# Causal masking in the attention stage: row maxima, exponentiated scores, and their constants and semaphores

A Trainium2 kernel in raw Bass, reviewed for correctness before it was run.

## The reference

~~~python
import numpy as np
import jax
import jax.numpy as jnp
def _softmax(x, axis=-1):
    return jax.nn.softmax(x, axis=axis)
def _gelu(x):
    return jax.nn.gelu(x, approximate=True)
def _silu(x):
    return jax.nn.silu(x)
def _sigmoid(x):
    return jax.nn.sigmoid(x)
def _layernorm(x, axis=-1, eps=1e-05):
    m = jnp.mean(x, axis=axis, keepdims=True)
    v = jnp.var(x, axis=axis, keepdims=True)
    return (x - m) / jnp.sqrt(v + eps)
def _scatter_add(tgt, idx, src, axis=0):
    return tgt.at[idx].add(src)
def _segment_sum(src, seg, n):
    return jax.ops.segment_sum(src, seg, n)
kernel_name = 'mk_seq_postln_d1_jaxref_r4_69a562'
def setup_inputs(seed: int=0):
    np.random.seed(seed)
    _w = jnp.asarray
    def _L0_attn_setup():
        import jax, jax.numpy as jnp
        import numpy as np
        B, L, D = (2, 512, 256)
        H, HD = (16, 64)
        LD = 64
        key = jax.random.key(seed)
        ks = jax.random.split(key, 6)
        s = lambda fan_in: 1.0 / np.sqrt(fan_in)
        x_bld = jax.random.normal(ks[0], (B, L, D), dtype=jnp.float32)
        Wq = jax.random.normal(ks[1], (D, H, HD), dtype=jnp.float32) * s(D)
        Wkv_down = jax.random.normal(ks[2], (D, LD), dtype=jnp.float32) * s(D)
        Wk_up = jax.random.normal(ks[3], (LD, H, HD), dtype=jnp.float32) * s(LD)
        Wv_up = jax.random.normal(ks[4], (LD, H, HD), dtype=jnp.float32) * s(LD)
        Wout = jax.random.normal(ks[5], (H, HD, D), dtype=jnp.float32) * s(H * HD)
        return {'x_bld': x_bld, 'Wq': Wq, 'Wkv_down': Wkv_down, 'Wk_up': Wk_up, 'Wv_up': Wv_up, 'Wout': Wout}
    _L0_attn_in = _L0_attn_setup()
    def _L0_ffn_setup():
        import math
        import jax, jax.numpy as jnp
        import numpy as np
        CAPACITY_FACTOR = 1.25
        key = jax.random.key(seed)
        ks = jax.random.split(key, 5)
        B, S, H, F, E = (4, 1024, 256, 256, 32)
        scale_in = 1.0 / math.sqrt(H)
        scale_mid = 1.0 / math.sqrt(F)
        return {'x': jax.random.normal(ks[0], (B, S, H), dtype=jnp.float32), 'w_router': jax.random.normal(ks[1], (H, E), dtype=jnp.float32) * scale_in, 'w_gate': jax.random.normal(ks[2], (E, H, F), dtype=jnp.float32) * scale_in, 'w_up': jax.random.normal(ks[3], (E, H, F), dtype=jnp.float32) * scale_in, 'w_down': jax.random.normal(ks[4], (E, F, H), dtype=jnp.float32) * scale_mid}
    _L0_ffn_in = _L0_ffn_setup()
    _d = {'L0_attn_x_bld': _L0_attn_in['x_bld'], 'L0_attn_Wq': _L0_attn_in['Wq'], 'L0_attn_Wkv_down': _L0_attn_in['Wkv_down'], 'L0_attn_Wk_up': _L0_attn_in['Wk_up'], 'L0_attn_Wv_up': _L0_attn_in['Wv_up'], 'L0_attn_Wout': _L0_attn_in['Wout'], 'L0_ffn_w_router': _L0_ffn_in['w_router'], 'L0_ffn_w_gate': _L0_ffn_in['w_gate'], 'L0_ffn_w_up': _L0_ffn_in['w_up'], 'L0_ffn_w_down': _L0_ffn_in['w_down']}
    _x0 = _d['L0_attn_x_bld']
    _d['L0_attn_x_bld'] = jax.random.normal(jax.random.fold_in(jax.random.key(seed), 1), (8, 1024, 256), dtype=_x0.dtype)
    del _x0
    return _d
def reference(L0_attn_x_bld, L0_attn_Wq, L0_attn_Wkv_down, L0_attn_Wk_up, L0_attn_Wv_up, L0_attn_Wout, L0_ffn_w_router, L0_ffn_w_gate, L0_ffn_w_up, L0_ffn_w_down):
    def _L0_attn_ref(x_bld, Wq, Wkv_down, Wk_up, Wv_up, Wout):
        import jax, jax.numpy as jnp
        import numpy as np
        B, L, D = (2, 512, 256)
        H, HD = (16, 64)
        LD = 64
        q_blhd = jnp.einsum('bld,dhk->blhk', x_bld, Wq)
        latent_bll = jnp.einsum('bld,dc->blc', x_bld, Wkv_down)
        k_blhd = jnp.einsum('blc,chk->blhk', latent_bll, Wk_up)
        v_blhd = jnp.einsum('blc,chk->blhk', latent_bll, Wv_up)
        attn = jnp.einsum('bqhd,bkhd->bhqk', q_blhd, k_blhd) / jnp.sqrt(jnp.asarray(HD, dtype=x_bld.dtype))
        l = x_bld.shape[1]
        mask = (jnp.arange(l)[None, :] <= jnp.arange(l)[:, None])[None, None]
        neg_inf = jnp.finfo(attn.dtype).min
        attn = jax.nn.softmax(jnp.where(mask, attn, neg_inf), axis=-1)
        y_blhd = jnp.einsum('bhqk,bkhd->bqhd', attn, v_blhd)
        return jnp.einsum('bqhd,hdo->bqo', y_blhd, Wout)
    def _L0_ffn_ref(x, w_router, w_gate, w_up, w_down):
        import math
        import jax, jax.numpy as jnp
        import numpy as np
        CAPACITY_FACTOR = 1.25
        B, S, H = x.shape
        E = w_gate.shape[0]
        T = B * S
        C = int(math.ceil(CAPACITY_FACTOR * T / E))
        xt = x.reshape(T, H)
        logits = xt @ w_router
        probs = jax.nn.softmax(logits, axis=-1)
        top1 = jnp.argmax(probs, axis=-1)
        gate = jnp.take_along_axis(probs, top1[:, None], axis=1)[:, 0]
        onehot = jax.nn.one_hot(top1, E, dtype=jnp.int32)
        pos = jnp.cumsum(onehot, axis=0)[jnp.arange(T), top1] - 1
        accepted = pos < C
        slot = jnp.where(accepted, top1 * C + pos, E * C)
        buf = jnp.zeros((E * C + 1, H), dtype=x.dtype).at[slot].set(xt)
        buf = buf[:E * C].reshape(E, C, H)
        g = jnp.einsum('ech,ehf->ecf', buf, w_gate)
        u = jnp.einsum('ech,ehf->ecf', buf, w_up)
        y = jnp.einsum('ecf,efh->ech', jax.nn.silu(g) * u, w_down)
        out_tok = y.reshape(E * C, H)[jnp.clip(slot, 0, E * C - 1)]
        out_tok = jnp.where(accepted[:, None], out_tok * gate[:, None], 0.0)
        return (xt + out_tok).reshape(B, S, H)
    x = L0_attn_x_bld
    x = _layernorm(x + _L0_attn_ref(x, L0_attn_Wq, L0_attn_Wkv_down, L0_attn_Wk_up, L0_attn_Wv_up, L0_attn_Wout), axis=-1)
    x = _layernorm(x + _L0_ffn_ref(x, L0_ffn_w_router, L0_ffn_w_gate, L0_ffn_w_up, L0_ffn_w_down), axis=-1)
    return x
_drawn_inputs = setup_inputs
def setup_inputs(seed=0):
    import zlib
    import numpy as np
    out = dict(_drawn_inputs(seed))
    spreads = {}
    factors = {}
    for name, (base, spread) in spreads.items():
        noise = np.random.default_rng([zlib.crc32(name.encode()), seed]).standard_normal(out[name].shape)
        drawn = base * np.exp(spread * noise) if base else spread * noise
        out[name] = jnp.asarray(drawn.astype(out[name].dtype))
    for name, factor in factors.items():
        out[name] = (out[name] * factor).astype(out[name].dtype)
    return out
~~~

## The kernel before

This version passed the check below.

Parts that the change does not touch are left out, as marked.

~~~python
import math
from contextlib import ExitStack
import numpy as np
import concourse.bass as bass
from concourse import mybir
ALU = mybir.AluOpType
ACT = mybir.ActivationFunctionType
AX = mybir.AxisListType
F32 = mybir.dt.float32
F32R = mybir.dt.float32r
BF16 = mybir.dt.bfloat16
I32 = mybir.dt.int32
P = 128
BANK = 512
EPS = 1e-5
MASKED = -1e30
FAR = 2.0 ** 22
def build_layer(nc, x, Wq, Wkv, Wk_up, Wv_up, Wout, w_router, w_gate, w_up, w_down, out):
    B, L, D = x.shape
    _, H, HD = Wq.shape
    LD = Wkv.shape[1]
    E, _, F = w_gate.shape
    T = B * L
    C = int(math.ceil(1.25 * T / E))
    NT = L // P
    NPAIR = H // 2
    KD = D // P
    KF = F // P
    HPB = BANK // P
    assert HD == 64 and LD == 64 and KD == 2 and KF == 2 and NT == 8 and D == 256 and C <= BANK
    SLOTS = E * C
    W = D + 2
    GATE, TOKEN = D, D + 1
    BLOCKS = [(r, min(P, C - r)) for r in range(0, C, P)]
    NB = len(BLOCKS)
    AHEAD = 8
    assert E % AHEAD == 0
    PAIRS = B * NPAIR
    NSLOT = 12
    SLOT = [(0, j) for j in range(HPB)] + [(1, j) for j in range(NT)]
    first_query = lambda t: P * max(0, SLOT[t][1] - HPB * SLOT[t][0])
    on_diagonal = lambda t: SLOT[t][1] >= HPB * SLOT[t][0]
    UNITS = ([(h, i, 0) for i in range(HPB) for h in range(2)]
             + [(h, i, k) for i in range(HPB, NT) for h in range(2) for k in range(2)])
    NU = len(UNITS)
    UNITS_AT = [range(2 * t, 2 * t + 2) for t in range(NSLOT)]
    assert NU == 2 * NSLOT
    NPROBS = 6
    NHEADS = NPAIR + 1
    NADD = 11
    ADDS_OF = [2, 2, 3, 4, 5, 5, 6, 7, 8, 9, 10, 11]
    slots_x = nc.dram_tensor("slots_x", [SLOTS, W], F32, kind="Internal").ap()
    x_tiles = x.rearrange("b (t p) d -> b p t d", p=P)
    out_tiles = out.rearrange("b (t p) d -> b p t d", p=P)
    out_rows = out.rearrange("b l d -> (b l) d")
    with ExitStack() as ctx:
        def sb(name, shape, dt=F32, stack=ctx):
            return stack.enter_context(nc.sbuf_tensor(name, shape, dt))
        def sem(name):
            return ctx.enter_context(nc.semaphore(name))
        turned_ps = [ctx.enter_context(nc.psum_tensor(f"turned_ps{i}", [P, 2, BANK], F32)) for i in range(2)]
        row_ps = [ctx.enter_context(nc.psum_tensor(f"row_ps{i}", [P, BANK], F32)) for i in range(2)]
        value_ps = ctx.enter_context(nc.psum_tensor("value_ps", [P, BANK], F32))
        misc_ps = ctx.enter_context(nc.psum_tensor("misc_ps", [P, BANK], F32))
        ident = sb("ident", [P, P])
        stat6 = sb("stat6", [P, 16, 6])
        mean_var = sb("mean_var", [P, 16, 2])
        var_eps = sb("var_eps", [P, 16])
        rstd = sb("rstd", [P, 16])
        minus_half = sb("minus_half", [P, 16])
        attn = ExitStack()
        ident_bf = sb("ident_bf", [P, P], BF16, attn)
        future_bf = sb("future_bf", [P, P], BF16, attn)
        past_bf = sb("past_bf", [P, P], BF16, attn)
        before_bf = sb("before_bf", [P, P], BF16, attn)
        ones_bf = sb("ones_bf", [P, P], BF16, attn)
        ones_f = sb("ones_f", [P, LD], F32, attn)
        expert_m = sb("expert_m", [P, E], F32, attn)
        expert_i = sb("expert_i", [P, E], I32, attn)
        x_in = [sb(f"x_in{i}", [P, NT, D], F32, attn) for i in range(2)]
        xT_hi = sb("xT_hi", [P, KD, L], F32R, attn)
        xT_lo = sb("xT_lo", [P, KD, L], F32R, attn)
        lat_hi = [sb(f"lat_hi{i}", [P, L], F32R, attn) for i in range(2)]
        lat_lo = [sb(f"lat_lo{i}", [LD + 1, L], F32R, attn) for i in range(2)]
        lat_keys = [sb(f"lat_keys{i}", [P, NT, LD], F32, attn) for i in range(2)]
        fold_hi = sb("fold_hi", [P, KD, NPAIR * P], F32R, attn)
        fold_lo = sb("fold_lo", [P, KD, NPAIR * P], F32R, attn)
        fold_v = sb("fold_v", [P, NPAIR, D], F32, attn)
        q_hl = [sb(f"q_hl{i}", [P, 2, L], F32R, attn) for i in range(2)]
        q_max = sb("q_max", [LD + 1, 2, 2, BANK], F32R, attn)
        probs = sb("probs", [P, NPROBS, 2, BANK], F32, attn)
# ... lines 92 to 129 left out
        ZR = 2
# ... lines 131 to 141 left out
        tail.close()
        const_ready = sem("const_ready")
        w_loaded = sem("w_loaded")
        zeroed = sem("zeroed")
# ... lines 146 to 150 left out
        wkv_split = sem("wkv_split")
        fold_hi_done = sem("fold_hi_done")
        xT_hi_done = sem("xT_hi_done")
        lat_hi_done = sem("lat_hi_done")
        lat_full_done = sem("lat_full_done")
        q_hi_done = sem("q_hi_done")
        rows_full = sem("rows_full")
        max_done = sem("max_done")
        max_combined = sem("max_combined")
        q_max_loaded = [sem(f"q_max_loaded{c}") for c in range(2)]
        turned_full = sem("turned_full")
        exp_done = sem("exp_done")
        values_done = sem("values_done")
        value_free = sem("value_free")
        added = sem("added")
        sums_turned = sem("sums_turned")
        inverse_done = sem("inverse_done")
        inverse_rows = sem("inverse_rows")
        normalised = sem("normalised")
        dve_step = sem("dve_step")
        var_ready = sem("var_ready")
        rstd_ready = sem("rstd_ready")
        x1_ready = sem("x1_ready")
        alone_step = sem("alone_step")
        alone_scale = sem("alone_scale")
        alone_ready = sem("alone_ready")
        alone_stored = sem("alone_stored")
        logit_ready = sem("logit_ready")
        gate_exp = sem("gate_exp")
        onehot_ready = sem("onehot_ready")
        routed = sem("routed")
# ... lines 182 to 194 left out
        FIRST_USES = ([("wqT", c) for c in range(4)] + [("wkT", 0), ("wvT", 0)]
# ... lines 196 to 199 left out
        FIRST = {u: i for i, u in enumerate(FIRST_USES)}
        first_bank = lambda n: turned_ps[n // 2 % 2][:, n % 2, :]
        EARLY, LATE = {}, {}
        for gp in range(PAIRS):
            b, p = divmod(gp, NPAIR)
            late = {t: [] for t in range(NSLOT)}
            late[0].append(("maxT", gp, 1))
            if gp + 1 < PAIRS:
# ... lines 208 to 212 left out
            if gp + 2 < PAIRS:
                late[9 if p == NPAIR - 2 else 8].append(("q", gp + 2, 0))
            if b and p == 0:
                for i in range(NT):
# ... lines 217 to 232 left out
        LAST = B - 1
        ENDING = ([("sums", PAIRS - 1, 1)] + [("proj", LAST, i) for i in range(NT)]
                  + [("x1T", LAST, hf, kd) for hf in range(2) for kd in range(KD)] + [("logits", LAST), ("pos", LAST)])
        MISC_USES = [("maxT", 0, 0)]
# ... lines 237 to 240 left out
        MISC = {u: i for i, u in enumerate(MISC_USES)}
# ... lines 242 to 258 left out
        NCONST = 18
        block = ctx.enter_context(nc.Block())
        @block.sync
        def _(sp):
# ... lines 263 to 269 left out
            for b in range(2):
                sp.dma_start(x_in[b][:, :, :], x_tiles[b]).then_inc(x_loaded[b], 16)
            sp.wait_ge(const_ready, 2)
            zero_view = slots_x.rearrange("(n r p) w -> n p r w", r=ZR, p=P)
            for n in range(zero_view.shape[0]):
                sp.dma_start(zero_view[n], zero_rows).then_inc(zeroed, 16)
            def load_q_max(gp, c):
                cols = slice(c * BANK, (c + 1) * BANK)
                sp.wait_ge(q_hi_done, 2 * gp + c + 1)
                for h in range(2):
                    sp.dma_start(q_max[0:LD, c, h, :].bitcast(F32), q_hl[gp % 2][h * LD:(h + 1) * LD, h, cols].bitcast(F32)
                                 ).then_inc(q_max_loaded[c], 16)
                wait_emptied(sp, ("maxT", gp, c))
# ... lines 283 to 285 left out
            for gp in range(PAIRS):
                b, p = divmod(gp, NPAIR)
                if gp:
                    sp.wait_ge(turned_full, NSLOT * gp)
                load_q_max(gp, 1)
                if gp + 1 < PAIRS:
                    sp.wait_ge(turned_full, NSLOT * gp + HPB)
                    load_q_max(gp + 1, 0)
                if b and p == 2:
# ... lines 295 to 311 left out
                    sp.dma_start(ex_x[0:nr, k, n, :], slots_x[e * C + r0:e * C + r0 + nr, :]).then_inc(ex_loaded[k], 16)
            for e in range(E):
                if e >= AHEAD:
                    sp.wait_ge(ex_sent[e % 4], 16 * NB * ((e - AHEAD) // 4 + 1))
                load_expert(e)
            for k in range(4):
                sp.wait_ge(ex_sent[k], 16 * NB * (E // 4))
        @block.gpsimd
        def _(pool):
            nc.gpsimd.memset(zero_rows[:, :, 0:TOKEN], 0.0).then_inc(const_ready, 1)
            nc.gpsimd.memset(zero_rows[:, :, TOKEN:W].bitcast(I32), int(FAR)).then_inc(const_ready, 1)
            nc.gpsimd.memset(mean_var[:, :, :], 0.0).then_inc(const_ready, 1)
            nc.gpsimd.iota(token_i[:, :], [[P, NT]], base=0, channel_multiplier=1).then_inc(const_ready, 1)
            nc.gpsimd.memset(earlier[:, :, :], 0.0).then_inc(const_ready, 1)
            nc.gpsimd.memset(ident[:, :], 0.0).then_inc(const_ready, 1)
            nc.gpsimd.memset(future_bf[:, :], 0.0).then_inc(const_ready, 1)
            nc.gpsimd.memset(past_bf[:, :], 0.0).then_inc(const_ready, 1)
            nc.gpsimd.memset(before_bf[:, :], 1.0).then_inc(const_ready, 1)
            nc.gpsimd.memset(ones_bf[:, :], 1.0).then_inc(const_ready, 1)
            nc.gpsimd.memset(minus_half[:, :], -0.5).then_inc(const_ready, 1)
            nc.gpsimd.iota(expert_i[:, :], [[1, E]], base=-E, channel_multiplier=0).then_inc(const_ready, 1)
            pool.wait_ge(const_ready, 12)
            nc.gpsimd.affine_select(out=ident[:, :], in_=ident[:, :], pattern=[[-1, P]], compare_op=ALU.not_equal,
                                    fill=1.0, base=0, channel_multiplier=1).then_inc(const_ready, 1)
            nc.gpsimd.affine_select(out=future_bf[:, :], in_=future_bf[:, :], pattern=[[-1, P]], compare_op=ALU.is_ge,
                                    fill=MASKED, base=0, channel_multiplier=1).then_inc(const_ready, 1)
            nc.gpsimd.affine_select(out=past_bf[:, :], in_=past_bf[:, :], pattern=[[1, P]], compare_op=ALU.is_ge,
                                    fill=MASKED, base=0, channel_multiplier=-1).then_inc(const_ready, 1)
            nc.gpsimd.affine_select(out=before_bf[:, :], in_=before_bf[:, :], pattern=[[1, P]], compare_op=ALU.is_gt,
                                    fill=0.0, base=0, channel_multiplier=-1).then_inc(const_ready, 1)
            nc.gpsimd.tensor_copy(expert_m[:, :], expert_i[:, :]).then_inc(const_ready, 1)
            nc.gpsimd.tensor_copy(token_f[:, :], token_i[:, :]).then_inc(const_ready, 1)
            nc.gpsimd.memset(ones_f[:, :], 1.0)
            pool.wait_ge(const_ready, NCONST)
            nc.gpsimd.tensor_copy(ident_bf[:, :], ident[:, :]).then_inc(const_ready, 1)
            pool.wait_ge(w_loaded, 16 * 7)
            nc.gpsimd.tensor_copy(wkv_hi[:, :, :], wkv2[:, :, :]).then_inc(wkv_split, 1)
            pool.wait_ge(wkv_split, 1)
            nc.gpsimd.tensor_tensor(wkv_lo[:, :, :], wkv2[:, :, :], wkv_hi[:, :, :].bitcast(F32), ALU.subtract
                                    ).then_inc(wkv_split, 1)
            pool.wait_ge(zeroed, 16 * (SLOTS // (ZR * P)))
            def add_probs(gp, t):
                c, j = SLOT[t]
                n = gp * NSLOT + t
                now = probs[:, n % NPROBS]
                q0 = first_query(t)
                pool.wait_ge(exp_done, n + 1)
                if c == 0 and j == 0:
                    if gp:
                        pool.wait_ge(misc_full, MISC["sums", gp - 1, 0] + 1)
                    nc.gpsimd.tensor_copy(sums[0][:, :, 0:P], now[:, :, 0:P]).then_inc(added, 1)
                elif j == 1:
                    if c == 1 and gp:
                        pool.wait_ge(misc_full, MISC["sums", gp - 1, 1] + 1)
                    before = probs[:, (n - 1) % NPROBS]
                    nc.gpsimd.tensor_tensor(sums[c][:, :, q0:BANK], before[:, :, q0:BANK], now[:, :, q0:BANK], ALU.add
                                            ).then_inc(added, 1)
                elif j > 1:
                    pool.wait_ge(added, gp * NADD + ADDS_OF[t] - 1)
                    nc.gpsimd.tensor_tensor(sums[c][:, :, q0:BANK], sums[c][:, :, q0:BANK], now[:, :, q0:BANK], ALU.add
                                            ).then_inc(added, 1)
            def divide(gp, c):
                dst = headsT[:, gp % NHEADS, c * BANK:(c + 1) * BANK]
                pool.wait_ge(value_free, 2 * gp + c + 1)
                pool.wait_ge(inverse_rows, 2 * gp + c + 1)
                nc.gpsimd.tensor_tensor(dst, dst, rinv_rows[c][:, :], ALU.mult).then_inc(normalised, 1)
            def roots(b, hf):
                tiles = slice(hf * HPB, (hf + 1) * HPB)
                pool.wait_ge(var_ready, b * 2 + hf + 1)
                nc.gpsimd.tensor_tensor(rstd[:, tiles], var_eps[:, tiles], minus_half[:, tiles], ALU.pow
                                        ).then_inc(rstd_ready, 1)
                pool.wait_ge(rstd_ready, b * 2 + hf + 1)
                nc.gpsimd.tensor_tensor(alone[:, 0, tiles], rstd[:, tiles], rstd[:, tiles], ALU.mult
                                        ).then_inc(alone_step, 1)
                pool.wait_ge(alone_step, b * 6 + hf * 3 + 1)
                nc.gpsimd.tensor_tensor(alone[:, 0, tiles], alone[:, 0, tiles], mean_var[:, tiles, 1], ALU.mult
                                        ).then_inc(alone_step, 1)
                pool.wait_ge(alone_step, b * 6 + hf * 3 + 2)
                nc.gpsimd.tensor_scalar(alone[:, 1, tiles], alone[:, 0, tiles], EPS / 4, None, ALU.add
                                        ).then_inc(alone_step, 1)
                pool.wait_ge(alone_step, b * 6 + hf * 3 + 3)
                nc.gpsimd.tensor_tensor(alone[:, 2, tiles], alone[:, 1, tiles], minus_half[:, tiles], ALU.pow
                                        ).then_inc(alone_scale, 1)
            def send(b, i):
                pool.wait_ge(send_ready, b + 1)
                nc.gpsimd.indirect_dma_start(
                    out=slots_x, out_offset=bass.IndirectOffsetOnAxis(ap=send_idx[:, i:i + 1], axis=0),
                    in_=x1[:, i, :], in_offset=None, bounds_check=SLOTS - 1, oob_is_err=False).then_inc(sent, 16)
            for gp in range(PAIRS):
                b, p = divmod(gp, NPAIR)
                for t in range(NSLOT):
                    add_probs(gp, t)
                    if gp and t == 4:
# ... lines 405 to 414 left out
            for i in range(NT):
                send(LAST, i)
            pool.wait_ge(sent, 16 * NT * B)
            pool.wait_ge(alone_stored, 16 * B)
            def root(e):
                part = slice(e % 4 * NB, (e % 4 + 1) * NB)
                pool.wait_ge(var_ready, 2 * B + e + 1)
                nc.gpsimd.tensor_tensor(rstd[:, part], var_eps[:, part], minus_half[:, part], ALU.pow
                                        ).then_inc(rstd_ready, 1)
                pool.wait_ge(rstd_ready, 2 * B + e + 1)
                nc.gpsimd.tensor_tensor(shift[:, part], neg_mean[:, part], rstd[:, part], ALU.mult
                                        ).then_inc(shift_ready, 1)
            def send_back(e):
                pool.wait_ge(ex_o_ready, e + 1)
                for n, (r0, nr) in enumerate(BLOCKS):
                    nc.gpsimd.indirect_dma_start(
# ... lines 431 to 442 left out
        def _(pe):
# ... lines 444 to 452 left out
            def full_of(use):
                return first_full if use in FIRST else misc_full
            pe.wait_ge(const_ready, NCONST + 1)
            pe.wait_ge(w_loaded, 16 * 7)
            for c in range(4):
# ... lines 458 to 480 left out
            for h in range(2):
                rows = slice(h * HD, (h + 1) * HD)
                for c in range(4):
                    bank = take(("V", h, c))
                    for j in (2 * c, 2 * c + 1):
                        mm = nc.tensor.matmul(bank[rows, (j % 2) * D:(j % 2 + 1) * D], wvT[rows, j * LD:(j + 1) * LD],
                                              wout_in[rows, j, :], start=True, stop=True)
                    mm.then_inc(first_full, 1)
            def product(bank, w_hi, w_lo, hf):
                passes = [(w, x, kd) for w, x in ((w_hi, xT_hi), (w_lo, xT_hi), (w_hi, xT_lo)) for kd in range(KD)]
                for n, (w, x, kd) in enumerate(passes):
                    mm = nc.tensor.matmul(bank, w[:, kd, :], x[:, kd, hf * BANK:(hf + 1) * BANK],
                                          start=(n == 0), stop=(n == len(passes) - 1))
                return mm
            def turn_x(b, c):
# ... lines 496 to 499 left out
                for k in range(HPB):
                    mm = nc.tensor.transpose(bank[:, k * P:(k + 1) * P], x_in[b % 2][:, t0 + k, kd * P:(kd + 1) * P],
                                             ident[:, :])
                mm.then_inc(full_of(use), 1)
# ... lines 504 to 509 left out
            def turn_latents(b):
# ... lines 511 to 513 left out
                for j in range(NT):
                    mm = nc.tensor.transpose(bank[:, j * LD:(j + 1) * LD], lat_full[:, j * P:(j + 1) * P], ident[0:LD, 0:LD])
                mm.then_inc(full_of(use), 1)
            def project_q(gp, hf):
# ... lines 518 to 522 left out
                bank = take(use)
                w = slice(p * P, (p + 1) * P)
                product(bank, fold_hi[:, :, w], fold_lo[:, :, w], hf).then_inc(full_of(use), 1)
            def row_scores(gp, u):
                h, i, k = UNITS[u]
                n = gp * NU + u
                b = gp // NPAIR
                if u in (0, 2 * HPB):
                    wait_emptied(pe, ("q", gp, u // (2 * HPB)))
                    if gp % NPAIR == 0:
                        wait_emptied(pe, ("lat", b, u // (2 * HPB)))
                if n >= 2:
                    pe.wait_ge(max_done, n - 1)
                k0, k1 = k * BANK, min((i + 1) * P, (k + 1) * BANK)
                dst = row_ps[n % 2]
                last = k1 == (i + 1) * P
                mm = nc.tensor.matmul(dst[:, 0:k1 - k0], q_hl[gp % 2][:, h, i * P:(i + 1) * P], lat_hi[b % 2][:, k0:k1],
                                      start=True, stop=not last)
                if last:
                    mm = nc.tensor.matmul(dst[:, k1 - k0 - P:k1 - k0], ident_bf[:, :], future_bf[:, :], start=False, stop=True)
                mm.then_inc(rows_full, 1)
            def turn_max(gp, c):
                use = ("maxT", gp, c)
                bank = take(use)
                if c == 0:
                    pe.wait_ge(max_done, gp * NU + 2 * HPB)
                else:
                    pe.wait_ge(max_combined, gp + 1)
                nc.tensor.transpose(bank[0:NT, 0:P], neg_max[c][:, :], ident[:, :]).then_inc(misc_full, 1)
            def turned_scores(gp, t):
                n = gp * NSLOT + t
                c, j = SLOT[t]
                b = gp // NPAIR
                if n >= 2:
                    pe.wait_ge(exp_done, n - 1)
                q0 = first_query(t)
                keys = slice(j * P, (j + 1) * P)
                cols = slice(c * BANK + q0, (c + 1) * BANK)
                for h in range(2):
                    dst = turned_ps[n % 2][:, h, q0:BANK]
                    nc.tensor.matmul(dst, lat_hi[b % 2][:, keys], q_hl[gp % 2][:, h, cols], start=True, stop=False)
                    if on_diagonal(t):
                        nc.tensor.matmul(turned_ps[n % 2][:, h, q0:q0 + P], ident_bf[:, :], past_bf[:, :],
                                         start=False, stop=False)
                    if h == 0 and j == 0:
                        pe.wait_ge(q_max_loaded[c], 48 * (gp + 1))
                    mm = nc.tensor.matmul(dst, lat_lo[b % 2][:, keys], q_max[:, c, h, q0:BANK], start=False, stop=True)
                mm.then_inc(turned_full, 1)
            def values(n0):
                for n in (n0, n0 + 1):
                    gp, t = divmod(n, NSLOT)
                    c, j = SLOT[t]
                    b = gp // NPAIR
                    if j == 0:
                        if 2 * gp + c:
                            pe.wait_ge(value_free, 2 * gp + c)
                        if gp % NPAIR == 0 and c == 0:
                            wait_emptied(pe, ("keys", b))
                    if n == n0:
                        pe.wait_ge(exp_done, n0 + 2)
                    q0 = first_query(t)
                    for h in range(2):
                        mm = nc.tensor.matmul(value_ps[h * LD:(h + 1) * LD, q0:BANK], lat_keys[b % 2][:, j, :],
                                              probs[:, n % NPROBS, h, q0:BANK], start=(j == 0),
                                              stop=(j == HPB * (c + 1) - 1))
                mm.then_inc(values_done, 1)
            def total(gp, c):
                bank = take(("sums", gp, c))
                pe.wait_ge(added, gp * NADD + (HPB if c == 0 else NADD))
                for h in range(2):
                    mm = nc.tensor.matmul(bank[h * LD:(h + 1) * LD, :], ones_f[:, :], sums[c][:, h, :], start=True, stop=True)
                mm.then_inc(misc_full, 1)
            def project_out(b, i):
                bank = take(("proj", b, i))
                if i % HPB == 0:
                    pe.wait_ge(normalised, 2 * (NPAIR * (b + 1) - 1) + i // HPB + 1)
                for j in range(NPAIR):
                    mm = nc.tensor.matmul(bank[:, 0:D], headsT[:, (NPAIR * b + j) % NHEADS, i * P:(i + 1) * P], fold_v[:, j, :],
                                          start=(j == 0), stop=(j == NPAIR - 1))
                mm.then_inc(misc_full, 1)
            def turn_x1(b, hf, kd):
                bank = take(("x1T", b, hf, kd))
                pe.wait_ge(x1_ready, b * 2 + hf + 1)
                for k in range(HPB):
                    mm = nc.tensor.transpose(bank[:, k * P:(k + 1) * P], x1[:, hf * HPB + k, kd * P:(kd + 1) * P], ident[:, :])
                mm.then_inc(misc_full, 1)
            def route(b):
                bank = take(("logits", b))
                for i in range(NT):
                    for kd in range(KD):
                        mm = nc.tensor.matmul(bank[:, i * E:(i + 1) * E], x1T[:, kd, i * P:(i + 1) * P],
                                              wr[:, kd, :], start=(kd == 0), stop=(kd == KD - 1))
                mm.then_inc(misc_full, 1)
            def count(b):
                bank = take(("pos", b))
                pe.wait_ge(onehot_ready, b + 1)
                nc.tensor.matmul(bank[:, 0:NT * E], before_bf[:, :], onehot[:, :, :].rearrange("p t e -> p (t e)"),
                                 start=True, stop=False)
                for d in range(1, NT):
                    nc.tensor.matmul(bank[:, d * E:NT * E], ones_bf[:, :],
                                     onehot[:, 0:NT - d, :].rearrange("p t e -> p (t e)"), start=False, stop=False)
                nc.tensor.matmul(bank[:, 0:NT * E], ones_bf[:, :], earlier[:, :, :].rearrange("p t e -> p (t e)"),
                                 start=False, stop=True).then_inc(misc_full, 1)
            STAGES = {"xT": turn_x, "lat": make_latents, "keys": turn_latents, "q": project_q, "maxT": turn_max,
                      "sums": total, "proj": project_out, "x1T": turn_x1, "logits": route, "pos": count}
# ... lines 628 to 702 left out
        def _(act):
            for name, dst in (("wkT", wkT), ("wvT", wvT)):
                use = (name, 0)
                bank = wait_full(act, use)
                nc.scalar.copy(dst, bank).then_inc(free_of(use), 1)
            for h in range(2):
                for kd in range(KD):
# ... lines 710 to 723 left out
            def high_latents(b, hf):
                cols = slice(hf * BANK, (hf + 1) * BANK)
                bank = wait_full(act, ("lat", b, hf))
                nc.scalar.copy(lat_hi[b % 2][:, cols], bank).then_inc(lat_hi_done, 1)
                nc.scalar.copy(lat_full[:, cols], bank[0:LD, :]).then_inc(lat_full_done, 1)
            def high_q(gp, hf):
                cols = slice(hf * BANK, (hf + 1) * BANK)
                bank = wait_full(act, ("q", gp, hf))
                nc.scalar.copy(q_hl[gp % 2][0:LD, 0, cols], bank[0:LD, :])
                nc.scalar.copy(q_hl[gp % 2][LD:, 1, cols], bank[LD:, :]).then_inc(q_hi_done, 1)
            def copy_x1T(b, hf, kd):
                use = ("x1T", b, hf, kd)
                bank = wait_full(act, use)
                nc.scalar.copy(x1T[:, kd, hf * BANK:(hf + 1) * BANK], bank).then_inc(free_of(use), 1)
            STAGES = {"xT": high_x, "lat": high_latents, "q": high_q, "x1T": copy_x1T}
            def exponentials(gp, t):
# ... lines 740 to 742 left out
                if n >= NPROBS:
                    before = n - NPROBS
                    act.wait_ge(values_done, before // 2 + 1)
                    act.wait_ge(added, before // NSLOT * NADD + ADDS_OF[before % NSLOT])
                nc.scalar.activation(probs[:, n % NPROBS, :, q0:BANK], turned_ps[n % 2][:, :, q0:BANK], ACT.Exp
                                     ).then_inc(exp_done, 1)
            def copy_heads(gp, c):
                if gp >= NHEADS and gp % NPAIR == 1 and c == 0:
                    act.wait_ge(misc_full, MISC["proj", gp // NPAIR - 1, NT - 1] + 1)
                last = gp * NSLOT + (HPB - 1 if c == 0 else NSLOT - 1)
                act.wait_ge(values_done, last // 2 + 1)
                nc.scalar.copy(headsT[:, gp % NHEADS, c * BANK:(c + 1) * BANK], value_ps[:, :]).then_inc(value_free, 1)
            def pass_alone(b, i):
# ... lines 756 to 758 left out
                if i == NT - 1:
                    ins.then_inc(alone_ready, 1)
            def gate_exponentials(b):
                act.wait_ge(logit_ready, b + 1)
# ... lines 763 to 793 left out
            def activate(e):
                for f in range(KF):
                    act.wait_ge(ex_g_full, e * KF + f + 1)
                    nc.scalar.activation(ex_s[:, e % 4, f, :], turned_ps[f][:, 0, 0:C], ACT.Silu).then_inc(ex_s_ready, 1)
            def normalise_out(e):
                act.wait_ge(shift_ready, e + 1)
                for n, (r0, nr) in enumerate(BLOCKS):
                    k = e % 4 * NB + n
                    last = nc.scalar.activation(ex_y[0:nr, e % 4, n, :], ex_y[0:nr, e % 4, n, :], ACT.Identity,
                                                bias=shift[0:nr, k:k + 1], scale=rstd[0:nr, k:k + 1])
                last.then_inc(ex_o_ready, 1)
            for e in range(0, E, 2):
                for u in range(2):
# ... lines 807 to 813 left out
        def _(dve):
            steps = [0]
            def step(ins):
                steps[0] += 1
                ins.then_inc(dve_step, 1)
            def settle():
                dve.wait_ge(dve_step, steps[0])
# ... lines 821 to 826 left out
            for h in range(2):
                for kd in range(KD):
                    use = ("A", h, kd)
                    part = lambda w: w[:, kd, :].rearrange("p (j h c) -> p j h c", h=2, c=LD)[:, :, h, :]
                    dve.wait_ge(fold_hi_done, h * KD + kd + 1)
                    bank = wait_full(dve, use)
# ... lines 833 to 842 left out
            def low_latents(b, hf):
# ... lines 844 to 847 left out
                cols = slice(hf * BANK, (hf + 1) * BANK)
                nc.vector.tensor_tensor(lat_lo[b % 2][0:LD, cols], bank[0:LD, :], lat_hi[b % 2][0:LD, cols].bitcast(F32),
                                        ALU.subtract).then_inc(free_of(use), 1)
            def copy_keys(b):
# ... lines 852 to 854 left out
            def low_q(gp, hf):
# ... lines 856 to 858 left out
                cols = slice(hf * BANK, (hf + 1) * BANK)
                q = q_hl[gp % 2]
                nc.vector.tensor_tensor(q[LD:, 0, cols], bank[0:LD, :], q[0:LD, 0, cols].bitcast(F32), ALU.subtract)
                nc.vector.tensor_tensor(q[0:LD, 1, cols], bank[LD:, :], q[LD:, 1, cols].bitcast(F32), ALU.subtract
                                        ).then_inc(free_of(use), 1)
            def row_max(gp, u):
                h, i, k = UNITS[u]
                n = gp * NU + u
                c = i // HPB
                width = min((i + 1) * P, (k + 1) * BANK) - k * BANK
                at = h * HPB + i % HPB
                if u in (0, 2 * HPB) and gp:
                    dve.wait_ge(misc_full, MISC["maxT", gp - 1, c] + 1)
                dst = neg_max[0][:, at:at + 1] if c == 0 else unit_max[:, at, k:k + 1]
                dve.wait_ge(rows_full, n + 1)
                ins = nc.vector.tensor_reduce(dst, row_ps[n % 2][:, 0:width], AX.X, ALU.max, negate=True)
                ins.then_inc(max_done, 1)
                if u == NU - 1:
                    dve.wait_ge(max_done, n + 1)
                    nc.vector.tensor_reduce(neg_max[1][:, :], unit_max[:, :, :], AX.X, ALU.min).then_inc(max_combined, 1)
            def copy_max(gp, c):
                use = ("maxT", gp, c)
                if gp:
                    dve.wait_ge(q_max_loaded[c], 48 * gp)
                bank = wait_full(dve, use)
                nc.vector.tensor_copy(max_rows[c][:, :], bank[0:NT, 0:P]).then_inc(misc_free, 1)
            def invert(gp, c):
                use = ("sums", gp, c)
                n = 2 * gp + c
                bank = wait_full(dve, use)
                nc.vector.transpose(sums_cols[:, :], bank).then_inc(misc_free, 1)
                wait_emptied(dve, use)
# ... lines 891 to 900 left out
            def add_x(b, i):
# ... lines 902 to 905 left out
                bank = wait_full(dve, use)
                nc.vector.tensor_tensor(x1[:, i, 0:D], bank[:, 0:D], x_in[b % 2][:, i, :], ALU.add).then_inc(misc_free, 1)
                if i % HPB:
                    statistics(b, i - 1)
                if i % HPB == HPB - 1:
                    statistics(b, i)
            def variance(b, hf):
                tiles = slice(hf * HPB, (hf + 1) * HPB)
                settle()
                for i in range(hf * HPB, (hf + 1) * HPB):
                    last = nc.vector.bn_aggr(mean_var[:, i, :], stat6[:, i, :])
                step(last)
                settle()
                nc.vector.tensor_scalar(var_eps[:, tiles], mean_var[:, tiles, 1], EPS, None, ALU.add).then_inc(var_ready, 1)
            def normalise(b, hf):
                dve.wait_ge(rstd_ready, b * 2 + hf + 1)
                for i in range(hf * HPB, (hf + 1) * HPB):
                    last = nc.vector.tensor_scalar(x1[:, i, 0:D], x1[:, i, 0:D], mean_var[:, i, 0:1], rstd[:, i:i + 1],
                                                   ALU.subtract, ALU.mult)
                last.then_inc(x1_ready, 1)
            over = lambda k: rt[:, k, :].unsqueeze(2).to_broadcast([P, NT, E])
            each = expert_m[:, :].unsqueeze(1).to_broadcast([P, NT, E])
# ... lines 928 to 942 left out
            def place(b):
# ... lines 944 to 965 left out
                settle()
                nc.vector.tensor_scalar(token_f[:, :], token_f[:, :], float(L), None, ALU.add).then_inc(routed, 1)
                nc.vector.tensor_copy(send_idx[:, :], rt[:, 8, :]).then_inc(send_ready, 1)
            STAGES = {"xT": low_x, "lat": low_latents, "keys": copy_keys, "q": low_q, "maxT": copy_max, "sums": invert,
# ... lines 970 to 1011 left out
            def add_to_rows(e):
# ... lines 1013 to 1015 left out
                for n, (r0, nr) in enumerate(BLOCKS):
# ... lines 1017 to 1019 left out
                    last = nc.vector.scalar_tensor_tensor(ex_y[0:nr, e % 4, n, :], ex_ring[2 + bank][0:nr, 0:D],
                                                          row[:, GATE:TOKEN], row[:, 0:D], ALU.mult, ALU.add)
                    last.then_inc(ex_y_free[bank], 1)
                for n, (r0, nr) in enumerate(BLOCKS):
                    bank, uses = y_use(e, n)
# ... lines 1025 to 1044 left out
_INS = ["L0_attn_x_bld", "L0_attn_Wq", "L0_attn_Wkv_down", "L0_attn_Wk_up", "L0_attn_Wv_up", "L0_attn_Wout",
        "L0_ffn_w_router", "L0_ffn_w_gate", "L0_ffn_w_up", "L0_ffn_w_down"]
_OUT = "layer_out"
def kernel(**inputs):
# ... lines 1049 to 1052 left out
    for name in _INS:
        a = np.ascontiguousarray(inputs[name])
        arrays["in_" + name] = a
        aps.append(nc.dram_tensor("in_" + name, a.shape, mybir.dt.from_np(a.dtype), kind="ExternalInput").ap())
    aps.append(nc.dram_tensor(_OUT, inputs["L0_attn_x_bld"].shape, F32, kind="ExternalOutput").ap())
# ... lines 1058 to 1061 left out
~~~

## The change

The change takes the causal mask off TensorE. Row maxima of diagonal blocks are now masked and reduced in one VectorE instruction that adds a precomputed `future` tile and yields the negated maximum. The turned scores are exponentiated unmasked, and GpSimd then zeroes the future triangle of `probs` in place. A new `kept` semaphore tells TensorE when a diagonal slot is ready, and the unit order within a query tile becomes key half first, head second.

~~~diff
--- before.py
+++ after.py
@@ -40,12 +40,13 @@
     SLOT = [(0, j) for j in range(HPB)] + [(1, j) for j in range(NT)]
     first_query = lambda t: P * max(0, SLOT[t][1] - HPB * SLOT[t][0])
     on_diagonal = lambda t: SLOT[t][1] >= HPB * SLOT[t][0]
     UNITS = ([(h, i, 0) for i in range(HPB) for h in range(2)]
-             + [(h, i, k) for i in range(HPB, NT) for h in range(2) for k in range(2)])
+             + [(h, i, k) for i in range(HPB, NT) for k in range(2) for h in range(2)])
     NU = len(UNITS)
     UNITS_AT = [range(2 * t, 2 * t + 2) for t in range(NSLOT)]
     assert NU == 2 * NSLOT
+    kept_by = lambda n: n // NSLOT * NT + sum(on_diagonal(t) for t in range(n % NSLOT + 1))
     NPROBS = 6
     NHEADS = NPAIR + 1
     NADD = 11
     ADDS_OF = [2, 2, 3, 4, 5, 5, 6, 7, 8, 9, 10, 11]
@@ -69,10 +70,10 @@
         rstd = sb("rstd", [P, 16])
         minus_half = sb("minus_half", [P, 16])
         attn = ExitStack()
         ident_bf = sb("ident_bf", [P, P], BF16, attn)
-        future_bf = sb("future_bf", [P, P], BF16, attn)
-        past_bf = sb("past_bf", [P, P], BF16, attn)
+        future = sb("future", [P, BANK], F32, attn)
+        masked_row = [sb(f"masked_row{i}", [P, BANK], BF16, attn) for i in range(2)]
         before_bf = sb("before_bf", [P, P], BF16, attn)
         ones_bf = sb("ones_bf", [P, P], BF16, attn)
         ones_f = sb("ones_f", [P, LD], F32, attn)
         expert_m = sb("expert_m", [P, E], F32, attn)
@@ -162,9 +163,9 @@
         exp_done = sem("exp_done")
         values_done = sem("values_done")
         value_free = sem("value_free")
         added = sem("added")
-        sums_turned = sem("sums_turned")
+        kept = sem("kept")
         inverse_done = sem("inverse_done")
         inverse_rows = sem("inverse_rows")
         normalised = sem("normalised")
         dve_step = sem("dve_step")
@@ -323,26 +324,25 @@
             nc.gpsimd.memset(mean_var[:, :, :], 0.0).then_inc(const_ready, 1)
             nc.gpsimd.iota(token_i[:, :], [[P, NT]], base=0, channel_multiplier=1).then_inc(const_ready, 1)
             nc.gpsimd.memset(earlier[:, :, :], 0.0).then_inc(const_ready, 1)
             nc.gpsimd.memset(ident[:, :], 0.0).then_inc(const_ready, 1)
-            nc.gpsimd.memset(future_bf[:, :], 0.0).then_inc(const_ready, 1)
-            nc.gpsimd.memset(past_bf[:, :], 0.0).then_inc(const_ready, 1)
+            nc.gpsimd.memset(future[:, :], 0.0).then_inc(const_ready, 1)
+            nc.gpsimd.memset(ones_f[:, :], 1.0).then_inc(const_ready, 1)
             nc.gpsimd.memset(before_bf[:, :], 1.0).then_inc(const_ready, 1)
             nc.gpsimd.memset(ones_bf[:, :], 1.0).then_inc(const_ready, 1)
             nc.gpsimd.memset(minus_half[:, :], -0.5).then_inc(const_ready, 1)
             nc.gpsimd.iota(expert_i[:, :], [[1, E]], base=-E, channel_multiplier=0).then_inc(const_ready, 1)
             pool.wait_ge(const_ready, 12)
             nc.gpsimd.affine_select(out=ident[:, :], in_=ident[:, :], pattern=[[-1, P]], compare_op=ALU.not_equal,
                                     fill=1.0, base=0, channel_multiplier=1).then_inc(const_ready, 1)
-            nc.gpsimd.affine_select(out=future_bf[:, :], in_=future_bf[:, :], pattern=[[-1, P]], compare_op=ALU.is_ge,
-                                    fill=MASKED, base=0, channel_multiplier=1).then_inc(const_ready, 1)
-            nc.gpsimd.affine_select(out=past_bf[:, :], in_=past_bf[:, :], pattern=[[1, P]], compare_op=ALU.is_ge,
-                                    fill=MASKED, base=0, channel_multiplier=-1).then_inc(const_ready, 1)
+            nc.gpsimd.affine_select(out=future[:, BANK - P:], in_=future[:, BANK - P:], pattern=[[-1, P]],
+                                    compare_op=ALU.is_ge, fill=MASKED, base=0, channel_multiplier=1
+                                    ).then_inc(const_ready, 1)
             nc.gpsimd.affine_select(out=before_bf[:, :], in_=before_bf[:, :], pattern=[[1, P]], compare_op=ALU.is_gt,
                                     fill=0.0, base=0, channel_multiplier=-1).then_inc(const_ready, 1)
             nc.gpsimd.tensor_copy(expert_m[:, :], expert_i[:, :]).then_inc(const_ready, 1)
             nc.gpsimd.tensor_copy(token_f[:, :], token_i[:, :]).then_inc(const_ready, 1)
-            nc.gpsimd.memset(ones_f[:, :], 1.0)
+            pool.sem_inc(const_ready, 1)
             pool.wait_ge(const_ready, NCONST)
             nc.gpsimd.tensor_copy(ident_bf[:, :], ident[:, :]).then_inc(const_ready, 1)
             pool.wait_ge(w_loaded, 16 * 7)
             nc.gpsimd.tensor_copy(wkv_hi[:, :, :], wkv2[:, :, :]).then_inc(wkv_split, 1)
@@ -355,8 +355,13 @@
                 n = gp * NSLOT + t
                 now = probs[:, n % NPROBS]
                 q0 = first_query(t)
                 pool.wait_ge(exp_done, n + 1)
+                if on_diagonal(t):
+                    nc.gpsimd.affine_select(out=now[:, :, q0:q0 + P], in_=now[:, :, q0:q0 + P], pattern=[[0, 2], [1, P]],
+                                            compare_op=ALU.is_ge, fill=0.0, base=0, channel_multiplier=-1
+                                            ).then_inc(kept, 1)
+                    pool.wait_ge(kept, kept_by(n))
                 if c == 0 and j == 0:
                     if gp:
                         pool.wait_ge(misc_full, MISC["sums", gp - 1, 0] + 1)
                     nc.gpsimd.tensor_copy(sums[0][:, :, 0:P], now[:, :, 0:P]).then_inc(added, 1)
@@ -534,14 +539,10 @@
                 if n >= 2:
                     pe.wait_ge(max_done, n - 1)
                 k0, k1 = k * BANK, min((i + 1) * P, (k + 1) * BANK)
                 dst = row_ps[n % 2]
-                last = k1 == (i + 1) * P
-                mm = nc.tensor.matmul(dst[:, 0:k1 - k0], q_hl[gp % 2][:, h, i * P:(i + 1) * P], lat_hi[b % 2][:, k0:k1],
-                                      start=True, stop=not last)
-                if last:
-                    mm = nc.tensor.matmul(dst[:, k1 - k0 - P:k1 - k0], ident_bf[:, :], future_bf[:, :], start=False, stop=True)
-                mm.then_inc(rows_full, 1)
+                nc.tensor.matmul(dst[:, 0:k1 - k0], q_hl[gp % 2][:, h, i * P:(i + 1) * P], lat_hi[b % 2][:, k0:k1],
+                                 start=True, stop=True).then_inc(rows_full, 1)
             def turn_max(gp, c):
                 use = ("maxT", gp, c)
                 bank = take(use)
                 if c == 0:
@@ -560,11 +561,8 @@
                 cols = slice(c * BANK + q0, (c + 1) * BANK)
                 for h in range(2):
                     dst = turned_ps[n % 2][:, h, q0:BANK]
                     nc.tensor.matmul(dst, lat_hi[b % 2][:, keys], q_hl[gp % 2][:, h, cols], start=True, stop=False)
-                    if on_diagonal(t):
-                        nc.tensor.matmul(turned_ps[n % 2][:, h, q0:q0 + P], ident_bf[:, :], past_bf[:, :],
-                                         start=False, stop=False)
                     if h == 0 and j == 0:
                         pe.wait_ge(q_max_loaded[c], 48 * (gp + 1))
                     mm = nc.tensor.matmul(dst, lat_lo[b % 2][:, keys], q_max[:, c, h, q0:BANK], start=False, stop=True)
                 mm.then_inc(turned_full, 1)
@@ -579,8 +577,10 @@
                         if gp % NPAIR == 0 and c == 0:
                             wait_emptied(pe, ("keys", b))
                     if n == n0:
                         pe.wait_ge(exp_done, n0 + 2)
+                    if on_diagonal(t):
+                        pe.wait_ge(kept, kept_by(n))
                     q0 = first_query(t)
                     for h in range(2):
                         mm = nc.tensor.matmul(value_ps[h * LD:(h + 1) * LD, q0:BANK], lat_keys[b % 2][:, j, :],
                                               probs[:, n % NPROBS, h, q0:BANK], start=(j == 0),
@@ -870,10 +870,15 @@
                 if u in (0, 2 * HPB) and gp:
                     dve.wait_ge(misc_full, MISC["maxT", gp - 1, c] + 1)
                 dst = neg_max[0][:, at:at + 1] if c == 0 else unit_max[:, at, k:k + 1]
                 dve.wait_ge(rows_full, n + 1)
-                ins = nc.vector.tensor_reduce(dst, row_ps[n % 2][:, 0:width], AX.X, ALU.max, negate=True)
-                ins.then_inc(max_done, 1)
+                if k * BANK + width == (i + 1) * P:
+                    nc.vector.tensor_tensor_reduce(masked_row[n % 2][:, 0:width], row_ps[n % 2][:, 0:width], future[:, BANK - width:],
+                                                   scale=-1.0, scalar=-MASKED, op0=ALU.add, op1=ALU.min, accum_out=dst
+                                                   ).then_inc(max_done, 1)
+                else:
+                    nc.vector.tensor_reduce(dst, row_ps[n % 2][:, 0:width], AX.X, ALU.max, negate=True
+                                            ).then_inc(max_done, 1)
                 if u == NU - 1:
                     dve.wait_ge(max_done, n + 1)
                     nc.vector.tensor_reduce(neg_max[1][:, :], unit_max[:, :, :], AX.X, ALU.min).then_inc(max_combined, 1)
             def copy_max(gp, c):
~~~

## The check

The check is the build for the chip, then a run in the instruction-level simulator with its race detector on. The run must end, and the outputs must be finite and agree with the reference within bounds. The ways it can end:

A. it passes
B. a data race: two accesses to the same memory (SBUF, PSUM or DRAM) that nothing orders, a PSUM bank conflict among them
C. a semaphore race: a wait that different increments can meet, or an increment or clear that is not ordered with a wait and can change what the wait sees
D. deadlock or hang: instructions wait on each other for ever, whether the build finds the cycle, the simulator stops, or the run times out
E. NaN or inf turns up in an output or on the way
F. wrong values: finite, but they differ from the reference by more than the check allows
G. a read of memory that was never written or still holds another tile's data, or an access out of bounds
H. the build refuses the kernel: no space, an operand or instruction that the hardware rules do not allow, or a check of the builder such as low-precision accumulation
I. the chip stops the program with an error

## The review, before the run

**Masked probabilities.** ACT writes a `probs` slot, and Pool edits it after `pool.wait_ge(exp_done, n + 1)`. PE reads it after `exp_done` and `pe.wait_ge(kept, kept_by(n))`. Diagonal slots are t = 0..3 and 8..11, eight per pair. `kept_by` gives 1..4 and 5..8 plus 8 per earlier pair, which equals the increments issued. Pool waits on the same value before reading its own output.

ACT overwrites slot n-6 only after `values_done` and `added`. PE increments `values_done` after its `kept` wait, so the in-place write is ordered before reuse.

**Mask geometry.** The select keeps `j - p >= 0`, with key on the partition and query on the free axis. Pattern `[[0, 2], [1, P]]` repeats it for both heads at `q0`. That is the old `past_bf` triangle.

**Overflow before masking.** Future scores are now exponentiated without a mask. With these weight scales a score has spread near 1, so a future score may exceed the causal maximum by about 10. exp gives about 2e4, which is finite in F32, and the select writes 0 over it.

**Row maxima.** `k * BANK + width == (i + 1) * P` holds for every i < 4, and for k = 1 when i >= 4. It fails for k = 0 with i >= 4. `future[:, BANK - width:]` puts the triangle on the last 128 columns. Taking the instruction as scale after op0 and `scalar` as the start of the reduction, the result is min(1e30, -(s + mask)), the negated maximum that `negate=True` gave. Only one input is in PSUM. The BF16 `masked_row` is never read, and a slightly rounded maximum would cancel in the softmax.

**Reuse of `masked_row[n % 2]`.** `row_max(n)` waits for `rows_full` n+1. PE posts that only after `pe.wait_ge(max_done, n - 1)`, so `row_max(n-2)` has completed. The same chain protects `row_ps`.

**Unit order.** There are still 24 units. u = 8 is still the first with c = 1, and u = 23 is still (1, 7, 1). The waits at u in (0, 8) and the final combine stay valid.

**Constants.** Twelve increments come before the wait for 12. Three selects, two copies and `pool.sem_inc(const_ready, 1)` bring the total to 18, and `ident_bf` makes 19. The early sequencer increment cannot satisfy 18 without every real one. VectorE sees `future` through PE's wait for 19 and then `rows_full`. `ones_f` now has its own increment.

**PSUM groups.** Row scores are a single start/stop matmul. Turned scores are start, then stop, over the same columns.

**Deadlock.** PE's `values` now needs Pool to have reached the same slot, a tighter bound than the six-slot `probs` ring gave. Pool's visible blocks are `sums(gp-1, 0)` at t = 0, placed after that slot's select, and `sums(gp-1, 1)` at t = 5. The next diagonal slot is t = 8. `zeroed` is fed by SP DMAs issued before any query load. `divide`, `roots` and `send` sit partly in omitted lines, but four unmasked slots (4..7) give slack around t = 4.

**Space and overlays.** `future` takes 2 KiB and the two `masked_row` tiles take 2 KiB, against 512 B removed, so 3584 B more per partition. Visible attention buffers plus guessed hidden ones come near 200 KB of the roughly 208 KiB that the Trainium skill's SBUF page calls usable. It probably fits, but the omitted allocations decide.

The `attn` stack suggests that expert buffers overlay attention memory. If so, the larger front part shifts those overlaps, and an expert prefetch guarded for one exact old neighbour would now race.

**Removed names.** `sums_turned`, `future_bf` and `past_bf` have no visible remaining use.

**Least trust.** The larger SBUF footprint deserves the least trust, both for capacity and for shifted overlays. Next are the builder's rules for `tensor_tensor_reduce` with a BF16 main output. Nothing visible breaks.

A 0.64, B 0.09, C 0.03, D 0.06, E 0.02, F 0.04, G 0.01, H 0.10, I 0.01

Forecast: A

## The result

The version passed the check. It also gave the right result on a Trainium2 chip.

## An earlier try

An earlier version of this change failed with a data race:

~~~text
RaceCondition: Single-core race (core 0)
WRITE(masked_row) without proper synchronization with prior op WRITE(masked_row) which is DVE instruction #24, but this WRITE is only synchronized with DVE instructions through #18.
Prior Instruction I-24036 : DVE TENSOR_TENSOR_REDUCE_ADD_MIN wait:S[rows_full]>=1 out=[dt.float32@masked_row_set:[[512, 128], [1, 128]], dt.float32@neg_max0_set:[[8, 128], [1, 1]]] in=[dt.float32@row_ps0_set:[[512, 128], [1, 128]], dt.float32@future_set+384:[[512, 128], [1, 128]], 1000000000000000000000000000000, -1] isa_opcode=174 verify=True op_name=TENSOR_TENSOR_REDUCE_ADD_MIN rd1_en=True subdim=0 shape=CustomDveShape.TTSS imm2=0.0 row=1 perf_max=0 stateful=False 
Current Instruction I-24038 : DVE TENSOR_TENSOR_REDUCE_ADD_MIN wait:S[rows_full]>=2 out=[dt.float32@masked_row_set:[[512, 128], [1, 128]], dt.float32@neg_max0_set+4:[[8, 128], [1, 1]]] in=[dt.float32@row_ps1_set:[[512, 128], [1, 128]], dt.float32@future_set+384:[[512, 128], [1, 128]], 1000000000000000000000000000000, -1] isa_opcode=174 verify=True op_name=TENSOR_TENSOR_REDUCE_ADD_MIN rd1_en=True subdim=0 shape=CustomDveShape.TTSS imm2=0.0 row=1 perf_max=0 stateful=False 
~~~

From that version to this one:

~~~diff
--- before.py
+++ after.py
@@ -66,19 +66,19 @@
         ident = sb("ident", [P, P])
         stat6 = sb("stat6", [P, 16, 6])
         mean_var = sb("mean_var", [P, 16, 2])
         var_eps = sb("var_eps", [P, 16])
         rstd = sb("rstd", [P, 16])
         minus_half = sb("minus_half", [P, 16])
         attn = ExitStack()
         ident_bf = sb("ident_bf", [P, P], BF16, attn)
         future = sb("future", [P, BANK], F32, attn)
-        masked_row = sb("masked_row", [P, BANK], F32, attn)
+        masked_row = [sb(f"masked_row{i}", [P, BANK], BF16, attn) for i in range(2)]
         before_bf = sb("before_bf", [P, P], BF16, attn)
         ones_bf = sb("ones_bf", [P, P], BF16, attn)
         ones_f = sb("ones_f", [P, LD], F32, attn)
         expert_m = sb("expert_m", [P, E], F32, attn)
         expert_i = sb("expert_i", [P, E], I32, attn)
         x_in = [sb(f"x_in{i}", [P, NT, D], F32, attn) for i in range(2)]
         xT_hi = sb("xT_hi", [P, KD, L], F32R, attn)
         xT_lo = sb("xT_lo", [P, KD, L], F32R, attn)
         lat_hi = [sb(f"lat_hi{i}", [P, L], F32R, attn) for i in range(2)]
@@ -866,19 +866,19 @@
                 n = gp * NU + u
                 c = i // HPB
                 width = min((i + 1) * P, (k + 1) * BANK) - k * BANK
                 at = h * HPB + i % HPB
                 if u in (0, 2 * HPB) and gp:
                     dve.wait_ge(misc_full, MISC["maxT", gp - 1, c] + 1)
                 dst = neg_max[0][:, at:at + 1] if c == 0 else unit_max[:, at, k:k + 1]
                 dve.wait_ge(rows_full, n + 1)
                 if k * BANK + width == (i + 1) * P:
-                    nc.vector.tensor_tensor_reduce(masked_row[:, 0:width], row_ps[n % 2][:, 0:width], future[:, BANK - width:],
+                    nc.vector.tensor_tensor_reduce(masked_row[n % 2][:, 0:width], row_ps[n % 2][:, 0:width], future[:, BANK - width:],
                                                    scale=-1.0, scalar=-MASKED, op0=ALU.add, op1=ALU.min, accum_out=dst
                                                    ).then_inc(max_done, 1)
                 else:
                     nc.vector.tensor_reduce(dst, row_ps[n % 2][:, 0:width], AX.X, ALU.max, negate=True
                                             ).then_inc(max_done, 1)
                 if u == NU - 1:
                     dve.wait_ge(max_done, n + 1)
                     nc.vector.tensor_reduce(neg_max[1][:, :], unit_max[:, :, :], AX.X, ALU.min).then_inc(max_combined, 1)
             def copy_max(gp, c):
~~~

## Which parts matter

Each of these was run through the same check:

- the change without its part at lines 583 to 875 (from `q0 = first_query(t)`) of the kernel before: failed with a data race ("RaceCondition: Single-core race (core 0) / READ(probs) without proper synchronization with prior op WRITE(probs) which is Pool instruction #26, but this READ is only synchronized with Pool instructions through #25. / Prior Instruction I-1154 :  PL TensorScalarAffineSelect wait:S[exp_done]>=1 out=[dt.float32@probs_set:[[6144, 128], [512, 2], [1, 128]]] in=[R[Pool_zero], dt.float32@probs_set:[[6144, 128], [512, 2], [1, 128]]] base=0 pattern=[[0, 2], [1, 128]] channel_multiplier=-1 compare_op=AluOpType.is_ge fill_value=nan  update:S[kept]++1")

## Why

**The scratch output of the masked maximum.** Every diagonal unit writes `masked_row`, which no visible line reads. The earlier try had one tile and failed. The second reported write waits for `rows_full` at 2, so it is unit 1, and the first waits at 1, so it is unit 0.

What orders unit n behind earlier units is TensorE's `pe.wait_ge(max_done, n - 1)`, which proves that units 0 to n-2 have ended. It applies only for `n >= 2`, so unit 1's scores are posted with no wait on unit 0's maximum. Program order on VectorE did not satisfy the race detector: the message says the second write is "only synchronized with DVE instructions through #18", while the prior write is #24.

Indexing by `n % 2` makes the sharers n and n-2, the distance that the existing wait already covers. No new wait was needed. `n` counts on from pair to pair, so the parity runs on unbroken across pairs. The change from one F32 tile to two BF16 tiles keeps the space at 2 KiB per partition. These two edits are the whole difference shown between the failing and the passing version.

**The in-place mask on `probs`.** A diagonal slot now has two writers in turn: ScalarE's exponential, then GpSimd's select. `exp_done` reports only the first. TensorE's `values` therefore also waits with `pe.wait_ge(kept, kept_by(n))`.

The run without the part that holds this wait failed with "READ(probs) without proper synchronization with prior op WRITE(probs)". The write named there is the select that waits `exp_done` at 1, the first slot. That the reader is the value matmul is inferred, since the message prints no reader. That run also dropped the masked maximum, whose own effect is not isolated.

The counts agree. Slots 0 to 3 and 8 to 11 are diagonal, giving 8 increments per pair, and `kept_by` adds `NT`, which is 8, for each earlier pair. An index one lower would let the matmul run before its own slot's select (not run).

**Reuse of a `probs` slot.** ScalarE waits for `values_done` and `added` before it writes a slot six steps later. Both signals come after `kept` waits, so no further wait on the select was required.

**The constant count.** Twelve increments come first, then three selects, two copies and `pool.sem_inc(const_ready, 1)`, making 18, the value of `NCONST`. Dropping `past_bf` without that increment would leave 17, and GpSimd would wait for ever (not run). VectorE's read of `future` rests on TensorE's wait for 19, carried on by `rows_full`.

**Numbers.** The add-then-scale reading gives min(1e30, -(s + mask)). If the scale came before the add, masked entries would be near -1e30 and would win the minimum. The pass rules that out.

Exponentiating future scores unmasked is safe for this input: the check, which fails a run on an inf on the way, passed, and the select replaces values and does not multiply them. Inputs with much larger scores were not run.

**Not settled.** The reordering of `UNITS` was in the failing try as well, and no run shows whether it is needed. Nor does any run separate the second tile from the change to BF16.

## On a chip

The result reports a correct run on a Trainium2 chip, so the values came out right there for the inputs that were run; a correct result there is still not proof that every ordering has margin. Whether the single `masked_row` would have done any harm on a chip is not shown, since the visible code never reads the tile; the Trainium skill's VectorE page gives measurements of stale reads between neighbouring Vector instructions, not of two writes to scratch.

## The review in hindsight

The forecast was right. The deciding step was the paragraph on `masked_row[n % 2]`: "PE posts that only after `pe.wait_ge(max_done, n - 1)`, so `row_max(n-2)` has completed." The earlier try, with one tile, failed between neighbouring units, a distance of one that this wait does not cover. The paragraph on masked probabilities also named the `kept` wait, whose part a run shows to be needed.

The least trust went to SBUF space and shifted overlays, partly on guessed sizes. The pass closes both. The earlier try, with the same footprint, had already got through the build. The two places where runs did fail, the scratch tile and the `kept` wait, were argued correctly but not ranked as the most fragile.

The review took add-then-scale as a reading of `tensor_tensor_reduce` and said so. Its score spread was an estimate, without a worked bound.

## What to carry to other kernels

When an instruction gains a scratch output, treat that output as a buffer, even if nothing reads it: find how many steps back the existing waits reach and keep at least that many copies. VectorE writes to the same bytes in program order did not pass the race detector without a wait or an explicit drain to order them. When a second engine edits a buffer in place, every reader of the edited bytes must be ordered after the editor, because the first writer's semaphore no longer means the data is ready.
